# A change to a kernel

A Trainium2 kernel in Tile. Each change is traced through the code before it is run; then its result is given, and at the end why.

## The inputs

From the reference program:

~~~python
kernel_name = 'mk_prb_d2_jaxref_r8_03e24e'
~~~

The reference program's inputs, by name, type and shape:

~~~text
L0_attn_x: float32 [8, 256, 128]
L0_attn_Wq: float32 [128, 128]
L0_attn_bq: float32 [128]
L0_attn_Wk: float32 [128, 128]
L0_attn_bk: float32 [128]
L0_attn_Wv: float32 [128, 128]
L0_attn_bv: float32 [128]
L0_attn_Wo: float32 [128, 128]
L0_attn_bo: float32 [128]
L0_ffn_gate_w: float32 [8, 128]
L0_ffn_experts_gate_up: float32 [8, 352, 128]
L0_ffn_experts_down: float32 [8, 128, 176]
L0_ffn_shared_gate_w: float32 [352, 128]
L0_ffn_shared_up_w: float32 [352, 128]
L0_ffn_shared_down_w: float32 [128, 352]
L0_ffn_shared_expert_gate_w: float32 [1, 128]
L1_attn_Wq: float32 [128, 1024]
L1_attn_bq: float32 [1024]
L1_attn_Wkv: float32 [128, 256]
L1_attn_bkv: float32 [256]
L1_attn_Wo: float32 [1024, 128]
L1_ffn_wg_red: float32 [16, 128]
L1_ffn_wg: float32 [8, 16]
L1_ffn_w1: float32 [8, 128, 512]
L1_ffn_b1: float32 [8, 512]
L1_ffn_w2: float32 [8, 512, 128]
L1_ffn_b2: float32 [8, 128]
~~~

## The kernel

This version passes the check below. Parts that the changes do not touch are left out, as marked.

~~~python
import math
from contextlib import ExitStack
import concourse.bass as bass
import concourse.tile as tile
from concourse import mybir
from concourse.bass import ds, ts
from concourse.masks import make_causal_mask, make_identity, make_upper_triangular
from concourse._compat import with_exitstack
F32 = mybir.dt.float32
I32 = mybir.dt.int32
AF = mybir.ActivationFunctionType
ALU = mybir.AluOpType
AX = mybir.AxisListType
P = 128
B, S, E = 8, 256, 128
NT = B * S
NTILE = NT // P
BLK = 512
NBLK = NT // BLK
TPB = BLK // P
H0, D0 = 16, 8
NG = 4
ROW = 32
NE = 8
IC = 88
NE0 = NE + 2
H1 = 8
FF1 = 512
NFT = FF1 // P
SH = 352
CH = (128, 128, 96)
GRP = 4
NS0 = 2 * NTILE + NE - 1
NS1 = NTILE + NE - 1
RING0 = 9
YT = 8
GIVE = 8
TILES = 40
SHARED = TILES + NS0 * 5 // 4 + 3
BACK = SHARED + 2
COMBINE = BACK + 6
NORM1 = (COMBINE + 7, COMBINE + 13, COMBINE + 19)
PROJECT1 = COMBINE + 13
EPS_LN = 1e-5
EPS_WG = 1e-4
MASKED = -3.0e38
@with_exitstack
def two_layer_kernel(
    ctx: ExitStack,
    tc: tile.TileContext,
    x: bass.AP,
    wq0: bass.AP,
    wk0: bass.AP,
    wvg0: bass.AP,
    wo0: bass.AP,
    qb0: bass.AP,
    kb0: bass.AP,
    bv0: bass.AP,
    bo0: bass.AP,
    gu0: bass.AP,
    dn0: bass.AP,
    wq1: bass.AP,
    bq1: bass.AP,
    wk1: bass.AP,
    wv1: bass.AP,
    bk1: bass.AP,
    bv1: bass.AP,
    wo1: bass.AP,
    wg_red: bass.AP,
    wg: bass.AP,
    w1: bass.AP,
    b1: bass.AP,
    w2: bass.AP,
    b2: bass.AP,
    pe: bass.AP,
    out: bass.AP,
):
    nc = tc.nc
    const = ctx.enter_context(tc.tile_pool(name="const", bufs=1))
    wp = ctx.enter_context(tc.tile_pool(name="weights", bufs=1))
    work = ctx.enter_context(tc.tile_pool(name="work", bufs=2))
    small = ctx.enter_context(tc.tile_pool(name="small", bufs=3))
    big = ctx.enter_context(tc.tile_pool(name="big", bufs=2, space=bass.MemoryType.PSUM))
    one = ctx.enter_context(tc.tile_pool(name="one", bufs=3, space=bass.MemoryType.PSUM))
    def big_tile(name):
        return big.tile([P, 1024], F32, tag="big", name=name)
    def bank(name):
        return one.tile([P, 512], F32, tag="bank", name=name)
    def held(name):
        return one.tile([P, 512], F32, tag="held", name=name, bufs=1)
    def seq(ins):
        return tc.keep_in_program_order(ins)
    def ctile(shape, name, pool=const):
        return pool.tile(shape, F32, tag=name, name=name)
    acc = ctile([P, NTILE, E], "acc")
    x_t = x.rearrange("(t p) c -> p t c", p=P)
    out_t = out.rearrange("(t p) c -> p t c", p=P)
    for blk in range(NBLK):
        nc.sync.dma_start(acc[:, ts(blk, TPB), :], x_t[:, ts(blk, TPB), :])
    wq0_s = ctile([P, E], "wq0_s", wp)
    wk0_s = ctile([P, E], "wk0_s", wp)
    wvg0_s = ctile([P, E + NE + 1], "wvg0_s", wp)
    nc.scalar.dma_start(wq0_s, wq0)
    nc.scalar.dma_start(wk0_s, wk0)
    nc.scalar.dma_start(wvg0_s, wvg0)
    ident = ctile([P, P], "ident")
    make_identity(nc, ident)
    minus_half = ctile([P, TPB], "minus_half")
    nc.gpsimd.memset(minus_half, -0.5)
    mx = [ctile([P, 2, P], f"mx{i}") for i in range(2)]
# ... lines 111 to 132 left out
        at = D0 * ((g + 1) % NG)
# ... lines 134 to 142 left out
    gu0_s = wp.tile([P, RING0, 4, IC], F32, tag="up", name="gu0_s")
    dn0_s = wp.tile([IC, RING0, 2, E], F32, tag="down", name="dn0_s")
    shu_s = ctile([P, 2, SH], "shu_s", wp)
    shd_s = ctile([P, len(CH), E], "shd_s", wp)
    wq1_s = ctile([P, H1, P], "wq1_s", wp)
    wk1_s = ctile([P, P], "wk1_s", wp)
# ... lines 149 to 159 left out
    def output_loads():
        wo0_v = wo0.rearrange("(g j d) c -> j g d c", g=NG, d=D0)
        for j in range(4):
            nc.sync.dma_start(wo0_s[ds(ROW * j, ROW), :], wo0_v[j])
        bv0_v = bv0.rearrange("(g j d x) -> j g d x", g=NG, d=D0, x=1)
        for j in range(4):
            nc.sync.dma_start(bv0_s[ds(ROW * j, ROW), :], bv0_v[j])
        nc.sync.dma_start(bo0_s, bo0.partition_broadcast(P))
# ... lines 168 to 187 left out
        nc.sync.dma_start(wvg1_s[:, :P], wv1)
        nc.sync.dma_start(wo1_s, wo1.rearrange("(h d) c -> d h c", d=P))
    SC1 = 1.0 / math.sqrt(P)
    def l1_scale():
        pairs = [(wq1_s, wq1_s), (bq1_s, bq1_s), (peq_s[:, :P], pe_s[:, :P])]
        for n in range(P // ROW):
            pairs.append((peq_s[:, ds(P + ROW * n, ROW)], pe_s[:, ds(S - ROW * (n + 1), ROW)]))
        for dst, src in pairs:
            seq(nc.gpsimd.tensor_scalar_mul(dst, src, SC1))
    tri = ctile([P, P], "tri")
    starts = ctile([P, NE, NTILE], "starts")
    steps = ctile([P, NTILE], "steps")
    lane = ctile([P, P], "lane")
    count = lane[:, :NS0]
    zeros = ctile([P, E], "zeros")
    spare = ctile([P, 1], "spare")
    masks = [ctile([P, P], f"mask{t}") for t in range(2)]
    reverse = ctile([P, P], "reverse")
    VW = D0 + 1
    va_flat = const.tile([P, NTILE * H0 * VW + ROW - VW], F32, tag="va", name="va")
    va = va_flat[:, : NTILE * H0 * VW].rearrange("p (t h d) -> p t h d", t=NTILE, h=H0)
    def more_constants():
        seq(nc.gpsimd.memset(mx[1], 0.0))
        seq(nc.gpsimd.memset(va_flat[:, NTILE * H0 * VW :], 0.0))
        seq(nc.gpsimd.memset(va[:, :, :, D0 : D0 + 1].rearrange("p t h x -> p t (h x)"), 1.0))
        make_upper_triangular(nc, tri, 1.0, diag=False)
        seq(nc.gpsimd.memset(starts, 1.0))
        seq(nc.gpsimd.memset(starts[:, :, 0:1], 0.0))
        for dst, step in ((steps, P), (lane, 1)):
            seq(nc.gpsimd.iota(
                dst,
                [[step, dst.shape[1]]],
                base=0,
                channel_multiplier=0,
                allow_small_or_imprecise_dtypes=True,
            ))
        seq(nc.gpsimd.memset(zeros, 0.0))
        make_causal_mask(nc, masks[0], mask_val=MASKED)
        seq(nc.gpsimd.memset(masks[1], 0.0))
        for n in range(P // ROW):
            rows = masks[1][ds(ROW * n, ROW), :]
            seq(nc.gpsimd.affine_select(
                out=rows,
                in_=rows,
                compare_op=ALU.is_ge,
                fill=MASKED,
                base=P - ROW * (n + 1),
                pattern=[[-1, P]],
                channel_multiplier=1,
            ))
            seq(nc.gpsimd.tensor_copy(
                reverse[:, ds(ROW * n, ROW)], ident[:, ds(P - ROW * (n + 1), ROW)]
            ))
    dram = ctx.enter_context(tc.tile_pool(name="dram", bufs=1, space=bass.MemoryType.DRAM))
    xd = [dram.tile([n * P, E], F32, name=f"xd{i}") for i, n in enumerate((NS0, NS1))]
    vd = dram.tile([NT, P], F32, name="vd")
    yg = [dram.tile([n * P, E], F32, name=f"yg{i}") for i, n in enumerate((NS0, NS1))]
    wqkp = wp.tile([P, 2, 4, NG, D0], F32, tag="wqk", name="wqkp")
    wq0_p, wk0_p = (wqkp[:, n].rearrange("p j g d -> p (j g d)") for n in range(2))
    def l0_weight_order(n):
        seq(nc.vector.tensor_copy(
            wqkp[:, n], (wq0_s, wk0_s)[n].rearrange("p (g j d) -> p j g d", g=NG, d=D0)
        ))
    xT = ctile([P, B, 3 * P], "xT")
    def tokens(n):
        return xT[:, n // 2, ds(n % 2 * P, P)]
    def block(blk):
        return xT[:, ds(2 * blk, 2), :S]
    xn0 = work.tile([P, NTILE, E], F32, tag="c", name="xn0", bufs=1)
    held_tokens = [[], []]
    class Norm:
        def __init__(self, layer, blk):
            self.layer, self.blk, self.name = layer, blk, f"{layer}_{blk}"
        def moments(self):
            self.mv = small.tile([P, TPB, 2], F32, tag="ln_mv", name=f"mv_{self.name}")
            st = small.tile([P, TPB, 6], F32, tag="ln_st", name=f"st_{self.name}")
            for t in range(TPB):
                seq(nc.vector.bn_stats(st[:, t, :], acc[:, self.blk * TPB + t, :]))
            for t in range(TPB):
                seq(nc.vector.bn_aggr(self.mv[:, t, :], st[:, t, :]))
            self.rs = small.tile([P, TPB], F32, tag="ln_rs", name=f"rs_{self.name}")
            seq(nc.gpsimd.tensor_scalar_add(self.rs, self.mv[:, :, 1], EPS_LN))
            seq(nc.gpsimd.tensor_tensor(self.rs, self.rs, minus_half, ALU.pow))
        def scaled(self):
            off = small.tile([P, TPB], F32, tag="ln_off", name=f"off_{self.name}")
            seq(nc.vector.scalar_tensor_tensor(
                off, self.mv[:, :, 0], -1.0, self.rs, ALU.mult, ALU.mult
            ))
            if self.layer:
                self.xn = work.tile([P, TPB, E], F32, tag="xn", name=f"xn_{self.name}", bufs=NBLK)
            else:
                self.xn = xn0[:, ts(self.blk, TPB), :]
            for t in range(TPB):
                held_tokens[self.layer].append(self.xn[:, t, :])
            for t in range(TPB):
                seq(nc.scalar.activation(
                    self.xn[:, t, :],
                    acc[:, self.blk * TPB + t, :],
                    AF.Identity,
                    bias=off[:, t : t + 1],
                    scale=self.rs[:, t : t + 1],
                ))
        def turned(self):
            ps = bank(f"lnT_{self.name}")
            for t in range(TPB):
                seq(nc.tensor.transpose(ps[:, ts(t, P)], self.xn[:, t, :], ident))
            seq(nc.scalar.copy(block(self.blk), ps.rearrange("p (b s) -> p b s", b=2)))
            if self.layer:
                ps = bank(f"lnR_{self.name}")
                for t in range(2):
                    seq(nc.tensor.matmul(
                        ps[:, ts(t, P)],
                        lhsT=self.xn[:, 2 * t + 1, :],
                        rhs=reverse,
                        start=True,
                        stop=True,
                    ))
                seq(nc.scalar.copy(
                    xT[:, ds(2 * self.blk, 2), S:],
                    ps[:, :S].rearrange("p (b s) -> p b s", b=2),
                ))
    def softmax8(lg, nm, n):
        m = small.tile([P, n], F32, tag="r_m", name=f"r_m_{nm}")
        seq(nc.vector.tensor_reduce(m, lg, AX.X, ALU.max))
        d = small.tile([P, n, NE], F32, tag="r_d", name=f"r_d_{nm}", bufs=2)
        seq(nc.vector.tensor_tensor(d, lg, m.unsqueeze(2).to_broadcast([P, n, NE]), ALU.subtract))
        seq(nc.scalar.activation(d, d, AF.Exp))
        yield
        s = small.tile([P, n], F32, tag="r_s", name=f"r_s_{nm}")
        seq(nc.vector.tensor_reduce(s, d, AX.X, ALU.add))
        r = small.tile([P, n], F32, tag="r_r", name=f"r_r_{nm}")
        seq(nc.vector.reciprocal(r, s))
        sc = small.tile([P, n, NE], F32, tag="r_sc", name=f"r_sc_{nm}", bufs=2)
        seq(nc.vector.tensor_tensor(sc, d, r.unsqueeze(2).to_broadcast([P, n, NE]), ALU.mult))
        return sc
    def first_max(sc, nm, n, oh, m):
        seq(nc.vector.tensor_reduce(m, sc, AX.X, ALU.max))
        key = small.tile([P, n, NE], F32, tag="f_key", name=f"f_key_{nm}", bufs=2)
        seq(nc.vector.tensor_tensor(key, sc, m.unsqueeze(2).to_broadcast([P, n, NE]), ALU.is_equal))
        upto = small.tile([P, n, NE], F32, tag="f_upto", name=f"f_upto_{nm}", bufs=1)
# ... lines 328 to 338 left out
    def routing(nm, oh, n, r):
        def st(shape, name, dtype=F32):
            return small.tile(shape, dtype, tag=f"d_{name}", name=f"d_{name}_{nm}", bufs=1)
        N = NTILE * NE
        nk = oh.shape[1]
        yield
        ps = bank(f"rank_{nm}")
# ... lines 346 to 368 left out
        slot = st([P, NTILE, NE], "slot")
# ... lines 370 to 392 left out
        at = st([P, nk, NTILE, NE], "at")
# ... lines 394 to 414 left out
    def clear_slots(layer):
        n = NS1 if layer else NS0
        cleared[layer] = nc.sync.dma_start(
            xd[layer].rearrange("(p t) c -> p t c", t=n),
            zeros.unsqueeze(1).to_broadcast([P, n, E]),
        ).ins.name
    given = [[], []]
    def give(layer, tiles, r):
        pos = r.pos[:, :, tiles[0] : tiles[-1] + 1]
        idx = small.tile([P, 2, NTILE], I32, tag="give", name=f"give{layer}_{tiles[0]}")
        n, nk = len(tiles), pos.shape[1]
        seq(nc.gpsimd.tensor_copy(idx[:, :nk, :n], pos))
        for i, t in enumerate(tiles):
            for k in range(nk):
                ins = nc.gpsimd.indirect_dma_start(
                    out=xd[layer],
                    out_offset=bass.IndirectOffsetOnAxis(ap=idx[:, k, i : i + 1], axis=0),
                    in_=held_tokens[layer][t],
                    in_offset=None,
                    bounds_check=xd[layer].shape[0] - 1,
                    oob_is_err=False,
# ... lines 436 to 440 left out
                if len(given[layer]) > 1:
                    tc.add_manual_dep(ins.ins, cleared[layer], behind)
    def take(dsts, table, index):
        idx = small.tile([P, GRP], I32, tag="idx", name="idx")
        n = len(dsts)
        seq(nc.gpsimd.tensor_copy(idx[:, :n], index))
        for k, dst in enumerate(dsts):
            seq(nc.gpsimd.indirect_dma_start(
                out=dst,
                out_offset=None,
                in_=table,
                in_offset=bass.IndirectOffsetOnAxis(ap=idx[:, k : k + 1], axis=0),
# ... lines 453 to 455 left out
    def slot_tokens(layer, g, r):
        xs = work.tile([P, GRP, E], F32, tag="xs", name=f"xs{layer}_{g}")
        n = min(GRP, (NS1 if layer else NS0) - g * GRP)
        ins = nc.sync.dma_start(
            xs[:, :n, :],
            xd[layer][ds(g * GRP * P, n * P), :].rearrange("(t p) c -> p t c", p=P),
        )
        for earlier in given[layer]:
            tc.add_manual_dep(ins.ins, earlier, behind)
        return xs
    def put_results(layer, g, ys):
        n = min(GRP, (NS1 if layer else NS0) - g * GRP)
        nc.sync.dma_start(
            yg[layer][ds(g * GRP * P, n * P), :].rearrange("(t p) c -> p t c", p=P), ys[:, :n, :]
        )
    lg0 = ctile([P, NTILE, NE + 1], "lg0")
    qk = {}
    def l0_values(blk):
        for t2 in range(blk * TPB, (blk + 1) * TPB, 2):
            ps = bank(f"vg_{t2}")
            pv = ps[:, : 2 * (E + NE + 1)].rearrange("p (t c) -> p t c", t=2)
# ... lines 477 to 485 left out
    def l0_project(blk, n):
        if n == 0:
            both = work.tile([P, 2, NG, BLK], F32, tag="qk", name=f"qk0_{blk}")
            qk[blk] = (both[:, 0], both[:, 1])
        dst = qk[blk][n]
        ps = bank(f"qk0_{blk}_{n}")
# ... lines 492 to 494 left out
        if blk > 1:
            both = work.tile([P, BLK], F32, tag="xn", name=f"qk0_all_{blk}_{n}", bufs=NBLK)
# ... lines 497 to 517 left out
    def l1_shift(blk):
        seq(nc.gpsimd.tensor_tensor(
            acc[:, ts(blk, TPB), :],
            acc[:, ts(blk, TPB), :],
            bvo1_s.unsqueeze(1).to_broadcast([P, TPB, E]),
            ALU.add,
        ))
    def l1_gate_weights():
        sq = small.tile([NE, 16], F32, tag="wg_sq", name="wg_sq")
        seq(nc.vector.tensor_tensor(sq, wg_s, wg_s, ALU.mult))
        n2 = small.tile([NE, 1], F32, tag="wg_n2", name="wg_n2")
        seq(nc.vector.tensor_reduce(n2, sq, AX.X, ALU.add))
        n1 = small.tile([NE, 1], F32, tag="wg_n1", name="wg_n1")
# ... lines 531 to 533 left out
        rn = small.tile([NE, 1], F32, tag="wg_rn", name="wg_rn")
        seq(nc.vector.reciprocal(rn, n1))
        unit = small.tile([NE, 16], F32, tag="wg_u", name="wg_u")
        seq(nc.vector.tensor_scalar(unit, wg_s, rn, None, ALU.mult))
        yield
        ps = bank("wgT")
# ... lines 540 to 542 left out
        unitT = small.tile([16, NE], F32, tag="wg_uT", name="wg_uT")
# ... lines 544 to 548 left out
    def l1_value_bias():
        wsum = work.tile([P, 4, E], F32, tag="xs", name="wo1_sum")
        for n in (4, 2, 1):
            src = wsum if n < 4 else wo1_s
            seq(nc.gpsimd.tensor_tensor(
                wsum[:, :n, :], src[:, :n, :], src[:, ds(n, n), :], ALU.add
            ))
        yield
        ps = bank("bvo1")
        seq(nc.tensor.matmul(
            ps[:, :E], lhsT=bv1_s.to_broadcast([P, P]), rhs=wsum[:, 0, :], start=True, stop=True
        ))
        seq(nc.vector.tensor_copy(bvo1_s, ps[:, :E]))
    ws0 = ctile([P, NTILE], "ws0")
    wr0 = ctile([P, 2, NTILE], "wr0")
    def l0_router():
# ... lines 565 to 567 left out
        oh = small.tile([P, 2, NTILE, NE], F32, tag="f_oh", name="f_oh_l0", bufs=1)
        first_max(sc, "l0a", NTILE, oh[:, 0], wr0[:, 0])
        yield
        rest = small.tile([P, NTILE, NE], F32, tag="r_rest", name="rest", bufs=1)
        seq(nc.vector.scalar_tensor_tensor(rest, oh[:, 0], -2.0, sc, ALU.mult, ALU.add))
        first_max(rest, "l0b", NTILE, oh[:, 1], wr0[:, 1])
        slots = routing("l0", oh, NS0, r0)
        next(slots)
        yield
        next(slots)
        yield
        yield from slots
    r0 = Routing()
    def l0_weights(i):
        if i >= NS0:
            return
        e = nc.sync.value_load(r0.expert_i[0:1, i : i + 1], min_val=0, max_val=NE - 1)
        nc.sync.dma_start(gu0_s[:, i % RING0], gu0[:, ds(e, 1)].rearrange("p e c n -> p (e c) n"))
        nc.sync.dma_start(dn0_s[:, i % RING0], dn0[:, ds(e, 1)].rearrange("p e c n -> p (e c) n"))
    xs0, xg0, h0, ys0 = {}, {}, {}, {}
    def silu_times(dst, half, g, u):
        seq(nc.scalar.activation(half, g, AF.Tanh, scale=0.5))
        seq(nc.vector.scalar_tensor_tensor(half, half, 1.0, g, ALU.add, ALU.mult))
        seq(nc.vector.scalar_tensor_tensor(dst, half, 0.5, u, ALU.mult, ALU.mult))
    def l0_turn(i):
        g, t = divmod(i, GRP)
        if t == 0 and (g + 1) * GRP < NS0:
            xs0[g + 1] = slot_tokens(0, g + 1, r0)
        ps = bank(f"xg0_{i}")
        seq(nc.tensor.transpose(ps[:, :P], xs0[g][:, t, :], ident))
        xg0[i] = work.tile([P, P], F32, tag="xg0", name=f"xg0_{i}")
        seq(nc.scalar.copy(xg0[i], ps[:, :P]))
    def l0_up(i):
        ps = bank(f"u0_{i}")
        for c in range(4):
            seq(nc.tensor.matmul(
                ps[:IC, ts(c, P)],
                lhsT=gu0_s[:, i % RING0, c, :],
                rhs=xg0.get(i),
                start=True,
                stop=True,
            ))
        sg = work.tile([IC, 2 * P], F32, tag="xgT", name=f"sg0_{i}")
        h0[i] = work.tile([IC, 2, P], F32, tag="h1", name=f"h0_{i}", bufs=3)
        silu_times(
            h0[i].rearrange("p c n -> p (c n)"), sg, ps[:IC, : 2 * P], ps[:IC, 2 * P :]
        )
    def l0_down(i):
        g, t = divmod(i, GRP)
        ps = bank(f"d0_{i}")
        for c in range(2):
            seq(nc.tensor.matmul(
                ps[:, :P],
                lhsT=h0[i][:, c, :],
                rhs=dn0_s[:, i % RING0, c, :],
                start=(c == 0),
                stop=(c == 1),
            ))
        if t == 0:
            ys0[g] = work.tile([P, GRP, E], F32, tag="ys", name=f"ys0_{g}")
        seq(nc.scalar.copy(ys0[g][:, t, :], ps[:, :P]))
        l0_weights(i + RING0)
        if t == GRP - 1 or i == NS0 - 1:
            put_results(0, g, ys0[g])
    yt0 = {}
    def l0_back(t):
        yt0[t] = work.tile([P, 2, E], F32, tag="yt", name=f"yt0_{t}", bufs=YT)
        take([yt0[t][:, k, :] for k in range(2)], yg[0], r0.pos[:, :, t])
    def l0_combine(t):
        a = acc[:, t, :]
        for k in range(2):
            seq(nc.vector.scalar_tensor_tensor(
                a, yt0[t][:, k, :], wr0[:, k, t : t + 1], a, ALU.mult, ALU.add
            ))
    hs0 = {}
    def shared_up(blk, c):
        n = CH[c]
        if c == 0:
            hs0[blk] = work.tile([P, len(CH), BLK], F32, tag="c", name=f"hs_{blk}", bufs=1)
        ps = [bank(f"sh_{blk}_{c}_{k}") for k in range(2)]
        for k in range(2):
            seq(nc.tensor.matmul(
                ps[k][:n, :],
                lhsT=shu_s[:, k, ds(P * c, n)],
                rhs=block(blk),
                start=True,
                stop=True,
            ))
        sg = work.tile([P, BLK], F32, tag="xgT", name=f"sg_{blk}_{c}")
        silu_times(hs0[blk][:n, c, :], sg[:n, :], ps[0][:n, :], ps[1][:n, :])
    def shared_down(blk):
        h = hs0[blk]
        ps = bank(f"ds_{blk}")
        for t in range(TPB):
            for c, n in enumerate(CH):
                seq(nc.tensor.matmul(
                    ps[:, ts(t, P)],
                    lhsT=h[:n, c, ts(t, P)],
                    rhs=shd_s[:n, c, :],
                    start=(c == 0),
                    stop=(c == len(CH) - 1),
                ))
        for t in range(TPB):
            n = blk * TPB + t
            a = acc[:, n, :]
            seq(nc.vector.scalar_tensor_tensor(
                a, ps[:, ts(t, P)], ws0[:, n : n + 1], a, ALU.mult, ALU.add
            ))
    lg1 = ctile([P, NTILE, NE], "lg1")
    def l1_values(blk):
        v = work.tile([P, TPB, P], F32, tag="xs", name=f"v1_{blk}")
        for t2 in range(0, TPB, 2):
            ps = bank(f"vg1_{blk}_{t2}")
            pv = ps[:, : 2 * (P + NE)].rearrange("p (t c) -> p t c", t=2)
            n = blk * TPB + t2
            for t in range(2):
                seq(nc.tensor.matmul(
                    pv[:, t, :],
                    lhsT=tokens(n + t),
                    rhs=wvg1_s,
                    start=True,
                    stop=True,
                ))
            seq(nc.scalar.copy(v[:, ds(t2, 2), :], pv[:, :, :P]))
            seq(nc.scalar.copy(lg1[:, ds(n, 2), :], pv[:, :, P:]))
        nc.sync.dma_start(
            vd.rearrange("(t p) c -> p t c", p=P)[:, ts(blk, TPB), :], v
        )
    qk1 = {}
    def queries(blk):
        return xT[:, ds(2 * blk, 2), :].rearrange("p b (t c) -> p b t c", t=3)[:, :, 0:3:2, :]
    def l1_project(blk):
        qT = work.tile([P, H1, BLK], F32, tag="qk", name=f"qT1_{blk}")
        kT = work.tile([P, BLK], F32, tag="kT1", name=f"kT1_{blk}")
        qk1[blk] = (qT, kT)
        for h in range(-1, H1):
            pos = (pe_s if h < 0 else peq_s).unsqueeze(1).to_broadcast([P, 2, S])
            ps = bank(f"qk1_{blk}_{h}")
            seq(nc.tensor.matmul(
                ps,
                lhsT=wk1_s if h < 0 else wq1_s[:, h, :],
                rhs=block(blk) if h < 0 else queries(blk),
                start=True,
                stop=True,
            ))
            seq(nc.vector.scalar_tensor_tensor(
                (kT if h < 0 else qT[:, h, :]).rearrange("p (b s) -> p b s", b=2),
                ps.rearrange("p (b s) -> p b s", b=2),
                bk1_s if h < 0 else bq1_s[:, h : h + 1],
                pos,
                ALU.add,
                ALU.add,
            ))
            yield
    project1 = l1_project(0)
    routing0 = l0_router()
    plan = {}
    def at_place(n, f, *args):
        plan.setdefault(n, []).append((f, args))
    def l0_begin():
        for i in range(RING0):
            l0_weights(i)
        xs0[0] = slot_tokens(0, 0, r0)
    def l0_tile(i):
        if i > 1:
            l0_down(i - 2)
        if i < NS0:
            l0_up(i)
        if i + 1 < NS0:
            l0_turn(i + 1)
    for n in range(0, GIVE + 3, 2):
        at_place(n, lambda: next(routing0, None))
    at_place(GIVE, give, 0, range(NTILE), r0)
    at_place(TILES - 6, l0_begin)
    at_place(TILES + 20, clear_slots, 1)
    at_place(TILES - 1, l0_turn, 0)
    for i in range(NS0 + 2):
        at_place(TILES + i * 5 // 4, l0_tile, i)
    for blk in range(NBLK):
        for c in range(len(CH)):
            at_place(SHARED + 2 * (4 * blk + c), shared_up, blk, c)
        at_place(SHARED + 2 * (4 * blk + 3), shared_down, blk)
    for t in range(NTILE):
        at_place(BACK + t * 3 // 2, l0_back, t)
        at_place(COMBINE + t * 3 // 2, l0_combine, t)
    norm1 = [Norm(1, blk) for blk in range(NBLK)]
    for blk, n in enumerate(NORM1):
        at_place(n, norm1[blk].moments)
        at_place(n + 2, norm1[blk].scaled)
        at_place(n + 4, norm1[blk].turned)
    gate = l1_gate_weights()
    for n in range(4):
        at_place(TILES + 8 * n + 18, lambda: next(gate, None))
    at_place(TILES + 15, l1_scale)
    value_bias = l1_value_bias()
    for n in range(2):
        at_place(TILES + 4 * n + 22, lambda: next(value_bias, None))
    for n in range(H1 + 1):
        at_place(PROJECT1 + n, lambda: next(project1, None))
    for blk, n in enumerate(NORM1):
        at_place(n + 6, l1_values, blk)
        at_place(n + 3, l1_shift, blk)
    def between(place):
        for f, args in plan.pop(place, ()):
            f(*args)
    SC0 = 1.0 / math.sqrt(D0)
    NI = 2 * NG
    def max_scores(b, i, ps):
        g, half = divmod(i, 2)
        qT, kT = qk[b // 2]
        o = (b % 2) * S
        pv = ps.rearrange("p (j t k) -> p j t k", j=2, t=2)
        def mm(t, jj):
            r = ROW * (2 * half + jj)
            seq(nc.tensor.matmul(
                pv[:, jj, t, :],
                lhsT=qT[r : r + ROW, g, ds(o + t * P, P)],
                rhs=kT[r : r + ROW, g, ds(o, S)],
                start=True,
                stop=True,
            ))
        return [(mm, t, jj) for t in range(2) for jj in range(2)]
    def max_rows(b, i, ps):
        g, half = divmod(i, 2)
        pv = ps.rearrange("p (j t k) -> p j t k", j=2, t=2)
        m = mx[b % 2].rearrange("p t (j r) -> p j t r", r=ROW)
        seq(nc.vector.tensor_reduce(
            m[:, ds(2 * half, 2), :, D0 * ((g + 1) % NG)], pv, AX.X, ALU.max, negate=True
        ))
    qas = work.tile([P, 2, NG, S], F32, tag="h", name="qas", bufs=1)
    def l0_augment(b):
        qT, _ = qk[b // 2]
        ps = bank(f"mT_{b}")
        for t in range(2):
            seq(nc.tensor.transpose(ps[:, ts(t, P)], mx[b % 2][:, t, :], ident))
        qa = qas[:, b % 2]
        for g in range(NG):
            seq(nc.vector.scalar_tensor_tensor(
                qa[:, g, :],
                ps[:, :S],
                turn[:, g : g + 1],
                qT[:, g, ds((b % 2) * S, S)],
                ALU.mult,
                ALU.add,
            ))
        return qa
    def exp_scores(b, i, qa, ps):
        g, half = divmod(i, 2)
        _, kT = qk[b // 2]
        o = (b % 2) * S
        pv = ps.rearrange("p (j c q) -> p j c q", j=2, c=2)
        def mm(c, jj):
            r = ROW * (2 * half + jj)
            seq(nc.tensor.matmul(
                pv[:, jj, c, :],
                lhsT=kT[r : r + ROW, g, ds(o + c * P, P)],
                rhs=qa[r : r + ROW, g, :],
                start=True,
                stop=True,
            ))
        return [(mm, c, jj) for c in range(2) for jj in range(2)]
    def exponentials(b, i, ps):
        eT = work.tile([P, 2, 2, S], F32, tag="e", name=f"eT_{b}_{i}", bufs=4)
        seq(nc.scalar.activation(eT.rearrange("p j c q -> p (j c q)"), ps, AF.Exp, scale=SC0))
        return eT
    def issue(*lists):
        for n in range(0, 4, 2):
            for calls in lists:
                for f, *args in calls[n : n + 2]:
                    f(*args)
    def l0_pv(b, g, eTs, po):
        for c in range(2):
            for j in range(4):
                o = ((2 * b + c) * H0 + 4 * g + j) * VW
                seq(nc.tensor.matmul(
                    po[ds(ROW * j, ROW), ts(g % 2, S)],
                    lhsT=va_flat[:, ds(o, ROW)],
                    rhs=eTs[j // 2][:, j % 2, c, :],
                    start=(c == 0),
                    stop=(c == 1),
                ))
    NQ = S // ROW
    def l0_normalise(b, gp, po, at):
        nm = f"{b}_{gp}"
        ot = work.tile([P, 2, NQ, ROW], F32, tag="ot0", name=f"ot0_{nm}", bufs=1)
        seq(nc.vector.transpose(ot.rearrange("p g n r -> p (g n r)"), po))
        rec = small.tile([P, 2, NQ], F32, tag="rec0", name=f"rec0_{nm}")
        seq(nc.vector.reciprocal(rec, ot[:, :, :, D0]))
        seq(nc.vector.tensor_tensor(
            at[:, :, ds(2 * gp, 2), :].rearrange("p n g d -> p g n d"),
            ot[:, :, :, :D0],
            rec.unsqueeze(3).to_broadcast([P, 2, NQ, D0]),
            ALU.mult,
        ))
    def l0_turn_back(b, at):
        aT = work.tile([P, S], F32, tag="aT0", name=f"aT0_{b}")
        seq(nc.vector.transpose(aT, at.rearrange("p n g d -> p (n g d)")))
        return aT
    def l0_finish(b, aT):
        po2 = bank(f"wo0_{b}")
        for t in range(2):
            seq(nc.tensor.matmul(
                po2[:, ts(t, P)], lhsT=aT[:, ts(t, P)], rhs=wo0_s, start=True, stop=True
            ))
        a = acc[:, ds(2 * b, 2), :].rearrange("p t c -> p (t c)")
        seq(nc.vector.tensor_tensor(a, po2[:, :S], a, ALU.add))
    def keep_warm(n):
        for _ in range(n):
            ps = bank("warm")
            seq(nc.tensor.matmul(ps, lhsT=ident, rhs=block(0), start=True, stop=True))
    def first_scores(i):
        pair = [big_tile(f"s1_0_{i + h}") for h in range(2)]
        issue(*(max_scores(0, i + h, pair[h]) for h in range(2)))
        return pair
    norm0 = [Norm(0, blk) for blk in range(NBLK)]
    ps = bank("warm_first")
    for _ in range(14):
        seq(nc.tensor.matmul(ps[:, :P], lhsT=ident, rhs=ident, start=True, stop=True))
    l0_weight_order(0)
    norm0[0].moments()
    l0_weight_order(1)
    norm0[1].moments()
    norm0[0].scaled()
    norm0[0].turned()
    norm0[1].scaled()
    norm0[2].moments()
    norm0[3].moments()
    output_loads()
    seq(nc.vector.tensor_scalar(qkb[:, 0, :], own, hb[:, 0:1], None, ALU.mult))
    seq(nc.vector.scalar_tensor_tensor(
        qkb[:, 1, :], own, hb[:, 1:2], turn, ALU.mult, ALU.add
    ))
    for n in range(2):
        for _ in l0_project(0, n):
            pass
    more_constants()
    pair = first_scores(0)
    norm0[1].turned()
    norm0[2].scaled()
    for n in range(NBLK):
        for h in range(2):
            max_rows(0, 2 * n + h, pair[h])
        l0_values(n)
        if n == 0:
            norm0[3].scaled()
            later_loads()
            clear_slots(0)
        if n + 1 < NBLK:
            pair = first_scores(2 * n + 2)
        if n + 2 < NBLK:
            norm0[n + 2].turned()
        if n < 2:
            keep_warm(1)
    next(routing0)
    ps = bank("bvo")
    seq(nc.tensor.matmul(
        ps[:, :E], lhsT=bv0_s.to_broadcast([P, P]), rhs=wo0_s, start=True, stop=True
    ))
    seq(nc.vector.tensor_tensor(bo0_s, ps[:, :E], bo0_s, ALU.add))
    for blk in range(NBLK):
        seq(nc.gpsimd.tensor_tensor(
            acc[:, ts(blk, TPB), :],
            acc[:, ts(blk, TPB), :],
            bo0_s.unsqueeze(1).to_broadcast([P, TPB, E]),
            ALU.add,
        ))
    def l0_drain(b, g, eTs, po, at):
        l0_pv(b, g, eTs, po)
        if g % 2 == 1:
            l0_normalise(b, g // 2, po, at)
    for n in range(1, TILES - 6, 2):
        at_place(n, keep_warm, 1)
    done = None
    late = None
    keep_warm(2)
    qa = l0_augment(0)
    for b in range(B):
        at = work.tile([P, NQ, NG, D0], F32, tag="at0", name=f"at0_{b}")
        for g in range(NG):
            if g % 2 == 0:
                po = held(f"pv0_{b}_{g}")
            eTs = []
            for half in range(2):
                i, i1 = 2 * g + half, 2 * g + 1 - half
                place = 2 * (b * NI + i)
                lists = []
                if b + 1 < B:
                    ps1 = big_tile(f"s1_{b + 1}_{i1}")
                    lists.append(max_scores(b + 1, i1, ps1))
                ps2 = big_tile(f"s2_{b}_{i}")
                issue(*lists, exp_scores(b, i, qa, ps2))
                if b + 1 < B:
                    max_rows(b + 1, i1, ps1)
                eTs.append(exponentials(b, i, ps2))
                between(place)
                if b % 2 == 0 and b + 2 < B and i in (2, 4):
                    later = l0_project(b // 2 + 1, i // 2 - 1)
                if b % 2 == 0 and b + 2 < B and i in (2, 3, 4, 5):
                    next(later, None)
                if i == NI - 1 and b + 1 < B:
                    qa = l0_augment(b + 1)
                if half == 0 and late is not None:
                    l0_drain(*late)
                    if g == 1 and done is not None:
                        l0_finish(*done)
                        done = None
                if i == 1 and done is not None:
                    done = (done[0], l0_turn_back(*done))
                between(place + 1)
            late = (b, g, eTs, po, at)
        done = (b, at)
    for n in sorted(plan):
        between(n)
    def l0_end(first, second):
        l1_scores(first)
        l1_maxima(first)
        l0_drain(*last0)
        l1_scores(second)
        l0_finish(B - 1, l0_turn_back(*done))
        norm1[NBLK - 1].moments()
        l1_maxima(second)
    last0 = late
    NQ1 = P // ROW
    NK1 = S // ROW
    vrep = const.tile([P, 2, NK1, P], F32, tag="va", name="vrep")
    score1 = ctile([P, NTILE], "score1")
    def l1_spread(b):
        for n in range(NQ1):
            nc.sync.dma_start(
                vrep[ds(ROW * n, ROW), b % 2],
                vd[ds(b * S, S), :].rearrange("(j k) c -> k j c", k=ROW),
            )
    def l1_router():
        sc = yield from softmax8(lg1, "l1", NTILE)
        oh = small.tile([P, 1, NTILE, NE], F32, tag="f_oh", name="f_oh_l1", bufs=1)
        first_max(sc, "l1", NTILE, oh[:, 0], score1)
        yield from routing("l1", oh, NS1, r1)
    def l1_weights(i):
        if i >= NS1:
            return
        w = ring[i % len(ring)]
        r = nc.sync.value_load(r1.expert_i[0:1, i : i + 1], min_val=0, max_val=NE - 1)
        nc.sync.dma_start(w[:, 0, :], w1[ds(r, 1)].rearrange("e c f -> c (e f)"))
# ... lines 1011 to 1015 left out
        nc.sync.dma_start(
            bias2[:, i % len(ring), :],
            b2[ds(r, 1), :].rearrange("e c -> (e c)").partition_broadcast(P),
        )
    xgT1, h1, ys1 = {}, {}, {}
    def l1_gathered(g):
        n = min(GRP, NS1 - g * GRP)
        ps = bank(f"xgT_{g}")
        for t in range(n):
            seq(nc.tensor.transpose(ps[:, ts(t, P)], ahead[g][:, t, :], ident))
        xgT1[g] = work.tile([P, GRP * P], F32, tag="xgT", name=f"xgT_{g}")
        seq(nc.vector.tensor_copy(xgT1[g][:, : n * P], ps[:, : n * P]))
        if (g + 2) * GRP < NS1:
            ahead.append(slot_tokens(1, g + 2, r1))
    def l1_up(i):
        g, t = divmod(i, GRP)
        ps = bank(f"u1_{i}")
        for f in range(NFT):
            seq(nc.tensor.matmul(
                ps[:, ts(f, P)],
                lhsT=ring[i % len(ring)][:, 0, ts(f, P)],
                rhs=xgT1[g][:, ts(t, P)],
                start=True,
                stop=True,
            ))
        h1[i] = work.tile([P, NFT, P], F32, tag="h1", name=f"h1_{i}", bufs=3)
        for f in range(NFT):
            seq(nc.scalar.activation(
                h1[i][:, f, :], ps[:, ts(f, P)], AF.Gelu, bias=own_b1[:, i, f : f + 1]
            ))
    def l1_down(i):
        g, t = divmod(i, GRP)
        n = i % len(ring)
        ps = bank(f"d1_{i}")
        for f in range(NFT):
            seq(nc.tensor.matmul(
                ps[:, :P],
                lhsT=h1[i][:, f, :],
                rhs=ring[n][:, 1, ts(f, E)],
                start=(f == 0),
                stop=(f == NFT - 1),
            ))
        if t == 0:
            ys1[g] = work.tile([P, GRP, E], F32, tag="ys", name=f"ys1_{g}")
        seq(nc.vector.tensor_tensor(ys1[g][:, t, :], ps[:, :P], bias2[:, n, :], ALU.add))
        l1_weights(i + len(ring))
        if t == GRP - 1 or i == NS1 - 1:
            put_results(1, g, ys1[g])
    def l1_experts():
        l1_gathered(0)
        for i in range(NS1 + 2):
            if i < NS1:
                l1_up(i)
            if i % GRP == GRP - 2 and (i // GRP + 1) * GRP < NS1:
                l1_gathered(i // GRP + 1)
            if i > 1:
                l1_down(i - 2)
            yield
# ... lines 1074 to 1076 left out
    for tag, n in (("up", 3), ("down", 2)):
        w = wp.tile([P, n, 2, FF1], F32, tag=tag, name=f"w_{tag}")
        ring += [w[:, i] for i in range(n)]
    bias2 = wp.tile([P, len(ring), E], F32, tag="wqk", name="bias2")
    PARTS = ((0, 0, H1), (1, 0, H1 // 2), (1, H1 // 2, H1 // 2))
    class Part:
        def __init__(self, b, k):
            self.b = b
            self.t, self.h0, self.nh = PARTS[k]
            self.nk = (self.t + 1) * P
            self.name = f"{b}_{k}"
# ... lines 1088 to 1090 left out
        u.ps = big_tile(f"s_{u.name}")
# ... lines 1092 to 1100 left out
    def l1_maxima(u):
        diag = u.sc[:, :, ds(u.t * P, P)]
        seq(nc.vector.tensor_tensor(
            diag, diag, masks[u.t].unsqueeze(1).to_broadcast([P, u.nh, P]), ALU.add
        ))
        u.m = small.tile([P, H1], F32, tag="m1", name=f"m1_{u.name}")
        seq(nc.vector.tensor_reduce(u.m[:, : u.nh], u.sc, AX.X, ALU.max, negate=True))
    def l1_exp(u):
        u.p = work.tile([P, u.nh, u.nk], F32, tag="e", name=f"p_{u.name}", bufs=4)
        u.sums = small.tile([P, H1], F32, tag="sums1", name=f"sums1_{u.name}")
        for h in range(u.nh):
            seq(nc.scalar.activation(
                u.p[:, h, :],
                u.sc[:, h, :],
                AF.Exp,
                bias=u.m[:, h : h + 1],
                accum_out=u.sums[:, h : h + 1],
            ))
    def l1_exp_table():
        seq(nc.scalar.activation(spare, minus_half[:, 0:1], AF.Exp))
    def l1_weigh(u):
        rec = small.tile([P, H1], F32, tag="rec1", name=f"rec1_{u.name}")
        seq(nc.vector.reciprocal(rec[:, : u.nh], u.sums[:, : u.nh]))
        engine = nc.vector if (u.b, u.t, u.h0) in ON_VECTOR else nc.gpsimd
        seq(engine.tensor_tensor(
            u.p, u.p, rec[:, : u.nh].unsqueeze(2).to_broadcast([P, u.nh, u.nk]), ALU.mult
        ))
    ON_VECTOR = ((6, 0, 0), (6, 1, H1 // 2), (7, 0, 0), (7, 1, H1 // 2))
    turned = {}
    def l1_turn(u):
        if u.t == 0:
            turned[u.b] = work.tile([P, H1, 3 * P], F32, tag="c", name=f"pT_{u.name}", bufs=1)
        seq(nc.vector.transpose(
            turned[u.b][:, ds(u.h0, u.nh), ds(u.t * P, u.nk)], u.p
        ))
    def l1_banks(b):
        return [bank(f"o_{b}_{n}") for n in range(NQ1 - 1)] + [held(f"o_{b}")]
    def l1_pv(b, tt, po):
        pT = turned[b]
        calls = []
        for n in range(NQ1):
            last = (n, NK1 - 1 - n)
            if len(tt) == 1 or n == 0:
                order = [((t,), j) for t in tt for j in range(last[t] + 1)]
            else:
                order = [(tt, 0), *(((1,), j) for j in range(n + 1, last[1] + 1))]
                order += [(tt, j) for j in range(1, n + 1)]
            at = 0
            for t, j in order:
                end = order[-1] == (t, j) or (n == 0 and j == last[t[0]])
                calls.append((at, n, t, j, j == 0, end))
                at += len(t)
        for at, n, t, j, start, stop in sorted(calls):
            r = ROW * n
            blocks = pT[r : r + ROW, :, ds((t[0] * NQ1 + j) * ROW, ROW)]
            if len(t) > 1:
                blocks = pT[r : r + ROW, :, : 2 * P].rearrange(
                    "p h (t k) -> p t h k", t=2
                )[:, :, :, ds(j * ROW, ROW)]
            seq(nc.tensor.matmul(
                po[n][:, ds(t[0] * H1 * ROW, len(t) * H1 * ROW)],
                lhsT=vrep[r : r + ROW, b % 2, j, :],
                rhs=blocks,
# ... lines 1164 to 1166 left out
    def l1_out(tt, po, oT):
        for n in range(NQ1):
            src = po[n].rearrange("p (t h q) -> p t h q", t=2, h=H1)
            dst = oT.rearrange("p h (n q) -> p n h q", q=ROW)[:, n : NK1 - n : NK1 - 1 - 2 * n]
            seq(nc.scalar.copy(dst[:, tt], src[:, tt]))
    def l1_finish(b, tt, oT):
        ps = (bank if b + 1 < B else big_tile)(f"wo1_{b}_{tt[0]}")
        for t in tt:
            for h in range(H1):
                seq(nc.tensor.matmul(
                    ps[:, ts(t, P)],
                    lhsT=oT[:, h, ts(t, P)],
                    rhs=wo1_s[:, h, :],
                    start=(h == 0),
                    stop=(h == H1 - 1),
                ))
        n, c = 2 * b + tt[0], ds(tt[0] * P, len(tt) * P)
        a = acc[:, ds(n, len(tt)), :].rearrange("p t c -> p (t c)")
        seq(nc.vector.tensor_tensor(a, ps[:, c], a, ALU.add))
        if b >= 6:
            nc.sync.dma_start(out_t[:, ds(n, len(tt)), :], acc[:, ds(n, len(tt)), :])
    def l1_route(pieces):
        for _ in range(pieces):
            next(routing1, None)
    def l1_first_weights():
        for i in range(len(ring)):
            l1_weights(i)
    def l1_back(n):
        yt1[n] = work.tile([P, 2, E], F32, tag="yt", name=f"yt1_{n}", bufs=YT)
        take([yt1[n][:, k, :] for k in range(2)], yg[1], r1.pos[:, 0, ds(n, 2)])
    def l1_combine(n):
        for k in range(2):
            a = acc[:, n + k, :]
            seq(nc.vector.scalar_tensor_tensor(
                a, yt1[n][:, k, :], score1[:, n + k : n + k + 1], a, ALU.mult, ALU.add
            ))
        if n < 12:
            nc.sync.dma_start(out_t[:, ds(n, 2), :], acc[:, ds(n, 2), :])
# ... lines 1205 to 1209 left out
    def at1(place, f, *args):
        between1.setdefault(place, []).append((f, args))
    def fill(b, k):
        for f, args in between1.get((b, k), ()):
            f(*args)
# ... lines 1215 to 1222 left out
    for n in range(4):
        at1((2, n - 1), give, 1, range(4 * n, 4 * n + 4), r1)
    at1((2, 2), lambda: ahead.append(slot_tokens(1, 0, r1)))
    at1((3, 0), lambda: ahead.append(slot_tokens(1, 1, r1)))
    experts1 = l1_experts()
    def l1_some(n):
        for _ in range(n):
            next(experts1, None)
    for n, tiles in enumerate((4, 3, 3, 3, 3, 3, 3, 3)):
        at1((3 + n // 3, n % 3), l1_some, tiles)
    for n, place in enumerate(((5, 2), (5, 2), (5, 2), (6, 0), (6, 2), (6, 2), (6, 2), (7, 0))):
        at1(place, l1_back, (2 * n + 12) % NTILE)
    for n, place in enumerate(((6, 1), (6, 1), (7, 2), (7, 2), (7, 2), (7, 2), (7, 2), (7, 2))):
        at1(place, l1_combine, (2 * n + 12) % NTILE)
    oT = None
    def l1_previous(b):
        nonlocal oT
        if b > 0:
            po = l1_banks(b - 1)
            l1_pv(b - 1, (0, 1), po)
            if b + 1 < B:
                l1_spread(b + 1)
            oT = work.tile([P, H1, S], F32, tag="h", name=f"oT_{b - 1}", bufs=1)
            l1_out(slice(None), po, oT)
    def l1_pieces(n):
        for _ in range(n):
            next(project1, None)
    for b in range(B):
        u = [Part(b, k) for k in range(len(PARTS))]
        if b % 2 == 0 and b + 2 < B:
            project1 = l1_project(b // 2 + 1)
# ... lines 1254 to 1294 left out
    oT = work.tile([P, H1, S], F32, tag="h", name=f"oT_{b}", bufs=1)
# ... lines 1296 to 1302 left out
def _positions(n, d):
    import numpy as np
    pos = np.arange(n, dtype=np.float32)[:, None]
    inv = np.exp(np.float32(-math.log(10000.0)) * np.arange(0, d, 2, dtype=np.float32) / np.float32(d))
    ang = pos * inv[None, :]
    pe = np.zeros((n, d), np.float32)
    pe[:, 0::2] = np.sin(ang)
    pe[:, 1::2] = np.cos(ang)
    return pe.T
def _layout(i):
    import numpy as np
    def head_rows(bias):
        rows = np.zeros((4, ROW, NG), np.float32)
        rows[:, :D0, :] = bias.reshape(NG, 4, D0).transpose(1, 2, 0)
        return rows
# ... lines 1318 to 1321 left out
    half = 2 * IC
    sg, su = i["L0_ffn_shared_gate_w"], i["L0_ffn_shared_up_w"]
    shared = [np.concatenate([sg[o : o + half], su[o : o + half]]) for o in (0, half)]
    gu = np.concatenate([i["L0_ffn_experts_gate_up"], np.stack(shared)])
    sd = i["L0_ffn_shared_down_w"]
# ... lines 1327 to 1356 left out
def kernel(**inputs):
# ... lines 1358 to 1363 left out
    for name, a in _layout(given).items():
        a = np.ascontiguousarray(a)
        arrays[f"in_{name}_dram"] = a
        args.append(
            nc.dram_tensor(
# ... lines 1369 to 1371 left out
    args.append(nc.dram_tensor("out_0_dram", (NT, E), F32, kind="ExternalOutput").ap())
# ... lines 1373 to 1377 left out
~~~

## The check

Each version is built for the chip and then run in the instruction-level simulator with its race detector on. The run must end, and the outputs must be finite and agree with the reference within bounds. A version can fail by a data race, a semaphore race, a deadlock, NaN or inf, wrong values, a read of memory that it has not written, or a refusal by the build. The simulator fills memory that was never written with NaN and refuses most reads of bytes that still belong to an earlier tile. Tile gives a tile its slot at its first write; tiles of one tag take their slots in the order in which the code first writes them, while other ready work may be reordered; a deadlock over slots is found when the kernel is built.

## Change 1, to the kernel above

~~~diff
--- before.py
+++ after.py
@@ -35,9 +35,9 @@
 RING0 = 9
 YT = 8
 GIVE = 8
-TILES = 40
-SHARED = TILES + NS0 * 5 // 4 + 3
-BACK = SHARED + 2
+SHARED = 10
+TILES = 29
+BACK = TILES + NS0 * 3 // 2 + 5
 COMBINE = BACK + 6
 NORM1 = (COMBINE + 7, COMBINE + 13, COMBINE + 19)
 PROJECT1 = COMBINE + 13
@@ -253,7 +253,8 @@
         return xT[:, n // 2, ds(n % 2 * P, P)]
     def block(blk):
         return xT[:, ds(2 * blk, 2), :S]
-    xn0 = work.tile([P, NTILE, E], F32, tag="c", name="xn0", bufs=1)
+    room = work.tile([P, NTILE + 2 * TPB, E], F32, tag="c", name="room", bufs=1)
+    xn0 = room[:, :NTILE, :]
     held_tokens = [[], []]
     class Norm:
         def __init__(self, layer, blk):
@@ -643,7 +644,9 @@
     def shared_up(blk, c):
         n = CH[c]
         if c == 0:
-            hs0[blk] = work.tile([P, len(CH), BLK], F32, tag="c", name=f"hs_{blk}", bufs=1)
+            last = work.tile([P, BLK], F32, tag="ys", name=f"hs_{blk}")
+            hs0[blk] = [room[:, ds(NTILE + TPB * k, TPB), :] for k in range(2)]
+            hs0[blk] = [h.rearrange("p t c -> p (t c)") for h in hs0[blk]] + [last]
         ps = [bank(f"sh_{blk}_{c}_{k}") for k in range(2)]
         for k in range(2):
             seq(nc.tensor.matmul(
@@ -654,7 +657,7 @@
                 stop=True,
             ))
         sg = work.tile([P, BLK], F32, tag="xgT", name=f"sg_{blk}_{c}")
-        silu_times(hs0[blk][:n, c, :], sg[:n, :], ps[0][:n, :], ps[1][:n, :])
+        silu_times(hs0[blk][c][:n, :], sg[:n, :], ps[0][:n, :], ps[1][:n, :])
     def shared_down(blk):
         h = hs0[blk]
         ps = bank(f"ds_{blk}")
@@ -662,7 +665,7 @@
             for c, n in enumerate(CH):
                 seq(nc.tensor.matmul(
                     ps[:, ts(t, P)],
-                    lhsT=h[:n, c, ts(t, P)],
+                    lhsT=h[c][:n, ts(t, P)],
                     rhs=shd_s[:n, c, :],
                     start=(c == 0),
                     stop=(c == len(CH) - 1),
@@ -742,7 +745,7 @@
     at_place(TILES + 20, clear_slots, 1)
     at_place(TILES - 1, l0_turn, 0)
     for i in range(NS0 + 2):
-        at_place(TILES + i * 5 // 4, l0_tile, i)
+        at_place(TILES + i * 3 // 2, l0_tile, i)
     for blk in range(NBLK):
         for c in range(len(CH)):
             at_place(SHARED + 2 * (4 * blk + c), shared_up, blk, c)
@@ -935,7 +938,7 @@
         l0_pv(b, g, eTs, po)
         if g % 2 == 1:
             l0_normalise(b, g // 2, po, at)
-    for n in range(1, TILES - 6, 2):
+    for n in range(1, SHARED, 2):
         at_place(n, keep_warm, 1)
     done = None
     late = None
~~~

### Trace

1. The diff, hunk by hunk.
 - Constants: `TILES` 40 to 29, `SHARED` 91 to 10, `BACK` 93 to 29 + 58 + 5 = 92 (`NS0` = 39), `COMBINE` 99 to 98. `NORM1` and `PROJECT1` shift with it.
 - `room`, tag "c", bufs=1, shape [P, 24, 128]; `xn0` becomes its first 16 rows.
 - `shared_up`: hidden chunks 0 and 1 go into `room`, chunk 2 into `last`, tag "ys", two slots.
 - `silu_times` destination and the `shared_down` lhsT are indexed `h[c]`.
 - `l0_tile(i)` moves to `TILES + i * 3 // 2`.
 - `keep_warm` runs at odd places 1 to 9 only.
 - Through `TILES`, also moved: `l0_begin` to 23, `l0_turn(0)` to 28, `clear_slots(1)` to 49, `l1_scale` to 44, gate pieces to 47, 55, 63, 71, and value bias pieces to 51 and 55.

2. Size and shape of `room`. It takes 24 * 128 * 4 = 12288 bytes per partition. The tag already holds `pT_` at 8 * 384 * 4 = 12288, so the tag does not grow. Chunk k is rows 16+4k to 20+4k, ending at 24, and `rearrange("p t c -> p (t c)")` gives 512 columns. `last` is 2048 bytes, the same as `[P, GRP, E]`. Operands stay in SBUF with fp32; `h[2][:96, ts(t,P)]` matches `shd_s[:96, 2, :]`. Nothing here is refused.

3. Does a shared write hit normalised tokens that `give` still reads? `give` reads rows 0 to 15 through `held_tokens`; the chunks write rows 16 to 23. They are disjoint. Chunks of block 1 reuse rows read by `shared_down(0)` within one tile, which the tile's tracked accesses order. Each chunk's c rows `[:n]` are written by `silu_times` before `shared_down` reads `[:n]`.

4. Tag "ys". First writes: hs_0 at 14, hs_1 at 22, hs_2 at 30, ys0_0 at l0_tile(2), place 32, then ys0_1 at l0_tile(6), place 29+9 = 38, then hs_3 also at 38 (tiles are put in the plan before shared work). hs_1's last read is at 24, so ys0_0 has a slot. ys0_0 is stored at l0_tile(5), place 36, and hs_2 is read at 32, so ys0_1 and hs_3 have slots. ys0_2 comes at l0_tile(10), place 44, after hs_3's read at 40. No cycle.

5. Tag "bank", three slots. `shared_up` needs two at once. `l0_project` may keep one across a yield (its body is partly left out), which makes three. Could routing keep another at place 10? Its last `next` is at place 10 and is placed in the plan before `shared_up(0, 0)`; no later call could finish an access. That is the printed limit of what can be closed; `routing` is partly left out.

6. Routed results. `l0_tile(40)` is at 29 + 60 = 89 and issues the last `put_results`; `l0_back(0)` is at 92. `l0_combine(3)` is at 102 and norm 0 moments at 105; tile 7 at 108 against 111; tile 11 at 114 against 117. The shared additions end at 40. Ordering holds in the plan.

7. The moved pieces on tag "xs". `work` has bufs=2 and "xs" gives no other count. Users in this phase are `slot_tokens` and `wsum = work.tile([P, 4, E], F32, tag="xs", name="wo1_sum")`. `l0_turn(k)` is called by `l0_tile(k-1)`, at place 29 + (k-1)*3//2:
 - k = 4: tile 3, place 33, writes xs0[2]; xs0[0] was last read by turn 3 at 32.
 - k = 16: tile 15, place 29+22 = 51, writes xs0[5].
 - k = 17: place 53. k = 18: place 54. k = 19: tile 18, place 29+27 = 56. k = 20: place 57.
 At place 51 the plan lists `l0_tile(15)` first (inserted in the earlier loop), then the first `next(value_bias)`.

8. Are both slots taken when `wsum` is first written? xs0[5] is written by `xs0[g + 1] = slot_tokens(0, g + 1, r0)` with g = 4, before `wsum` in the code, so it has its slot first, the one xs0[3] left after turn 15 at place 50. xs0[4] holds slot tiles 16 to 19 and is read by `transpose(ps[:, :P], xs0[g][:, t, :], ident)` in turns 16, 17, 18 and 19. xs0[5] is read in turns 20 to 23. So `wsum` must wait for turn 19 at the earliest, place 56.

9. Can turn 19 run without `wsum`? The second `next(value_bias)` is at 29 + 4 + 22 = 55 and emits `matmul(ps[:, :E], lhsT=bv1_s.to_broadcast([P, P]), rhs=wsum[:, 0, :], ...)` inside `seq`, i.e. `tc.keep_in_program_order`. Turn 19's transpose is also in `seq`, on the same engine, at place 56. TensorE therefore has to take the bias matmul before turn 19. According to the Trainium skill's TensorE page, matmuls start and complete in program order and only weight loads are pulled ahead, so the chip offers no way round either. The cycle is:
 - bias matmul waits for the `wsum` adds on GpSimd;
 - the first add waits for a slot of "xs";
 - the slot waits for turn 19's read of xs0[4];
 - turn 19 stands behind the bias matmul.
 The other slot, xs0[5], is freed only by turn 23, still later.

10. Test against the numbers before the change. Value bias ran at 62 and 66; turn 19 was in l0_tile(18) at 40 + 22 = 62, ahead of `wsum` in that place. xs0[4] was then free in program order. xs0[6], written by turn 20 at 63, could wait for `wsum` to be read at 66, while turn 24, its first reader, stood at 40 + 28 = 68. That arrangement has no cycle, so the count in step 9 agrees with the earlier version being buildable. The new stride of 3/2 spreads the tiles while the bias offsets of 22 and 26 stay.

11. Remaining moved places, briefly. Gate pieces use "small" tags and banks, their middle lines left out. `l1_scale` at 44 works on loaded weights with tracked accesses. `clear_slots(1)` at 49 comes well before the layer 1 scatters. `l0_begin` at 23 follows the end of routing at 10. None shows a fault ahead of the cycle.

12. Weighing. The room split and the "ys" sharing hold. The "xs" cycle depends only on printed places, two slots and forced TensorE order, so it is expected on every schedule. Slots are assigned at build, so the build should report a deadlock before any values exist.

Verdict before the run: it deadlocks (chance of passing: 4 in 100).

### Result

The version deadlocked.

~~~text
DeadlockException: Deadlock detected!
Tile wo1_sum_1921 (needed by I-1922, InstTensorTensor from kernel.py::554) is waiting for a slot of tag 'xs' of pool 'work' (bufs=2); all of that tag's slots are held by xs0_4_1725, xs0_5_1915.
If the tiles on a line above must be live at the same time, raise bufs= for their tag or give some of them another tag.
  line 1376, in kernel: with tile.TileContext(nc) as tc:
~~~

## Trying a fix

Steps 7 to 9 found this fault: wo1_sum waits for a slot of xs while xs0_4 and xs0_5 hold both. A repair has to put turn 19 ahead of the bias matmul; offset 27 does that and needs no third slot.

~~~diff
--- before.py
+++ after.py
@@ -765,5 +765,5 @@
     value_bias = l1_value_bias()
     for n in range(2):
-        at_place(TILES + 4 * n + 22, lambda: next(value_bias, None))
+        at_place(TILES + 4 * n + 27, lambda: next(value_bias, None))
     for n in range(H1 + 1):
         at_place(PROJECT1 + n, lambda: next(project1, None))
~~~

The pieces move to places 56 and 60. Place 56 lists l0_tile(18), hence turn 19, first. xs0_6, written at 57, waits for the matmul at 60, and its first reader, turn 24, stands at 63, so no cycle remains. bvo1_s is needed only at 108. The risk is a hidden fault elsewhere, mainly in bank use around left-out yields; the printed counts for banks and ys fit, so passing is likely. Chance of passing: 85 in 100.

The patched version passed the check.

The pass confirms that offset 27 removes the cycle and that no second fault shows in the check; the patched version was not run on a chip. It cures the fault and keeps the whole change. The two pieces come five places later, and the load of `xs0[6]` waits for the bias matmul. "A repair has to put turn 19 ahead" is too strong: a third slot for `xs`, or another tag for `wsum`, would break the cycle too.

## Why change 1 failed

The rule is that a tile waits for a slot until the last use of a tile holding one, and that use may not wait, directly or through other instructions, for any use of the waiting tile. That a slot is taken at the first write, in the order of first writes, comes from the check's text, the TensorE order from `seq` in the code. Before the change `wsum` came at place 62, after turn 19 there, with its matmul at 66, before turn 24 at 68.

On a chip. The build stops while the instructions are being ordered, so no program exists and nothing reaches a chip.

The trace in hindsight. Steps 7 to 9 decided it: places 50, 51, 55, 56 and 57 recount. Step 10's 62, 63, 66 and 68 also recount, and the patched version restores that order at 56, 57, 60 and 63. Steps 5 and 11 rested partly on left-out bodies: `routing`, `l0_project` and the middle of `l1_gate_weights`. The patched version keeps the `room` split and the `ys` sharing, and moves the bank `bvo1` from 55 to 60. Its pass settles those doubts for the check in that arrangement.

To carry over. When a change moves or restretches a pipeline, recount for each tile of a shared tag which tiles hold the slots at its first write, and whether the last use that would free one has to wait, by engine order or through other waits, for a use of the waiting tile.
